# A change to a kernel

A Trainium2 kernel in raw Bass. Each change is traced through the code before it is run; then its result is given, and at the end why.

## The inputs

The reference program's inputs, by name, type and shape:

~~~text
L0_attn_x: float32 [8, 1024, 256]
L0_attn_W_in: float32 [768, 256]
L0_attn_W_out: float32 [256, 256]
L0_ffn_routing_W: float32 [8, 256]
L0_ffn_expert_bias: float32 [8]
L0_ffn_sW1: float32 [256, 128]
L0_ffn_sb1: float32 [128]
L0_ffn_sW2: float32 [128, 256]
L0_ffn_sb2: float32 [256]
L0_ffn_rW1: float32 [8, 256, 128]
L0_ffn_rb1: float32 [8, 128]
L0_ffn_rW2: float32 [8, 128, 256]
L0_ffn_rb2: float32 [8, 256]
L0_c: float32 [8, 256]
L0_wmod: float32 [256, 1536]
~~~

## The kernel

This version passes the check below. Parts that the changes do not touch are left out, as marked.

~~~python
import concourse.bass as bass
from concourse import mybir
from contextlib import ExitStack
import numpy as np
B, S, D = 8, 1024, 256
P = 128
KD = D // P
H, DH = 16, 16
E = 8
NE = E + 1
HID = 4 * D // E
CT = 512
NT = CT // P
CB = S // CT
# ... lines 15 to 19 left out
QS = 32
SPL = 2 * (3 * E + 1)
LQ = 2 * QS
# ... lines 23 to 66 left out
def build(nc, x_d, w_in_d, w_out_d, rout_d, ebias_d, sw1_d, sb1_d, sw2_d, sb2_d,
          rw1_d, rb1_d, rw2_d, rb2_d, c_d, wmod_d, const_d, out_d):
    f32, f32r, bf16 = mybir.dt.float32, mybir.dt.float32r, mybir.dt.bfloat16
    ALU = mybir.AluOpType
    ACT = mybir.ActivationFunctionType
    AX = mybir.AxisListType
    EPS_LN, EPS_DEN = 1e-5, 1e-7
    ctx = ExitStack()
    with ctx:
        def sb(name, shape, dt=f32):
            return ctx.enter_context(nc.sbuf_tensor(name, shape, dt))
        def sem(name):
            return ctx.enter_context(nc.semaphore(name))
        const = sb("const", [P, sum(CONSTS.values()) - CONSTS["cfsel"]])
        cv, at = {}, 0
        for k, n in CONSTS.items():
            if k != "cfsel":
                cv[k] = const[:, at:at + n]
                at += n
        ident = cv["ident"]
        before = cv["before"].unsqueeze(1).to_broadcast([P, NT, E * E])
        after = cv["after"].unsqueeze(1).to_broadcast([P, NT, E * E])
        PC = ("-half", "half", "one", "eps", "1/D") + tuple(range(15, 0, -2))
        pool_c = sb("pool_c", [P, len(PC)])
        cfsel = sb("cfsel", [SPL // 2, E, P], bf16)
        winH = sb("winH", [P, KD, 3 * D], f32r)
# ... lines 93 to 101 stand in the diff
        mods = sb("mods", [P, 4, KD, B])
        gates = sb("gates", [P, 2, D])
        gate_rows = nc.dram_tensor("gate_rows", [B, 2 * D], f32).ap()
        bqkv = sb("bqkv", [P, 6, B])
        b1 = sb("b1", [P, B, NE])
        b1row = sb("b1row", [P, NE])
        blog = sb("blog", [LQ, B])
        xin = sb("xin", [P, XS, NT, D])
        x1 = sb("x1", [P, 2, NT, D])
        ntok = sb("ntok", [P, NT, D])
        stats = sb("stats", [P, 2, NT, 6])
        ms = sb("ms", [P, 2, 12, NT])
        n1H = sb("n1H", [P, KD, CT], f32r)
        n1L = sb("n1L", [P, KD, CT], f32r)
        n2H = sb("n2H", [P, 2, KD, CT], f32r)
        n2L = sb("n2L", [P, 2, KD, CT], f32r)
        NF = 18
        feat = sb("feat", [P, NF, KD, CT])
        K0, K1, Q0, Q1, V0, KS, KT3, KA, KT5, QSQ, QT3, QA, QT5, W = range(14)
        attn = feat[:, W + 1]
        gated = feat[:, W + 3].rearrange("p h (t d) -> p h t d", t=2)
        carry = sb("carry", [P, ND, KD])
        zero = sb("zero", [P, 1])
        prod = sb("prod", [P, CT])
        kcarry = sb("kcarry", [P, 1])
        denom = sb("denom", [P, 2, P])
        logT = sb("logT", [P, CT])
        route = sb("route", [P, 10, NT * E])
        L_, NEG, U, MX, RC, Z, Z2, PL, AC, CF = range(10)
        DN, SP = Z, RC
        pair = prod.rearrange("p (g t e j) -> p g t e j", g=2, t=NT, e=E)
        rank = route[:, L_]
        part = sb("part", [P, 2, NT, E], bf16)
        rest = sb("rest", [P, NT, E])
        split = sb("split", [P, NT, P])
        cfR = sb("cfR", [SPL, CT], f32r)
# ... lines 138 to 145 stand in the diff
        def tmp(n):
            v = flat[:, used[0]:used[0] + n]
            used[0] += n
            return v
        win_rows = tmp(6 * D).rearrange("p (m d) -> p m d", m=6)
# ... lines 151 to 157 stand in the diff
        rt_rows = tmp(D)
        gsign, gneg, gabs, gfull = tmp(2 * D), tmp(2 * D), tmp(2 * D), tmp(2 * D)
        assert used[0] <= NF * KD * CT
        late, at_late = hid.rearrange("p g t -> p (g t)"), [0]
        def tmp_late(n):
            v = late[:, at_late[0]:at_late[0] + n]
            at_late[0] += n
            return v
        w1f = [tmp_late(KD * HID).rearrange("p (k h) -> p k h", k=KD)] \
            + [x1[:, e // (E // 2), e % (E // 2)].rearrange("p (k h) -> p k h", k=KD) for e in range(E)]
        w1f_routed = x1.rearrange("p s t (k h) -> p (s t) k h", k=KD)
        cfself = fin.rearrange("p t d -> p (t d)")
        b1_rows, b1T, eb = tmp_late(HID), tmp_late(NE), tmp_late(1)
        rtF = tmp_late(KD * QS).rearrange("p (k e) -> p k e", k=KD)
        r2f, r2h, r2l = tmp_late(D), tmp_late(D), tmp_late(D)
        assert at_late[0] <= NG * CT and NT * D == KD * HID * (E // 2) and E * P == NT * D
        tr = [ctx.enter_context(nc.psum_tensor(f"tr{k}", [P, CT], f32)) for k in range(2)]
        ring = [ctx.enter_context(nc.psum_tensor(f"ring{k}", [P, CT], f32)) for k in range(2)]
        cfb = ctx.enter_context(nc.psum_tensor("cfb", [P, CT], f32))
        misc = ctx.enter_context(nc.psum_tensor("misc", [P, CT], f32))
        acc = [ctx.enter_context(nc.psum_tensor(f"acc{k}", [P, 2, D], f32)) for k in range(2)]
        x_loaded = [sem(f"x_loaded{p}") for p in range(CB)]
        stored = [sem(f"stored{p}") for p in range(CB)]
        stats_ready = [sem(f"stats{n}_ready") for n in range(2)]
# ... lines 182 to 185 left out
        high_ready = [sem(f"high{n}_ready") for n in range(2)]
        low_ready = [sem(f"low{n}_ready") for n in range(2)]
        ring_filled, ring_copied = sem("ring_filled"), sem("ring_copied")
        clipped = sem("clipped")
        squares = sem("squares")
        even_scaled = sem("q_even_scaled")
        odd_ready = sem("odd_ready")
        weighted = sem("values_weighted")
        weighted5 = sem("values_weighted_order_5")
        scanned = sem("prefix_sums")
        carried, kcarried = sem("carried"), sem("head_sums_carried")
        products = sem("order_products")
        added = sem("orders_added")
        numerator = sem("numerator")
        summed = sem("head_sums")
        ksum_ready, prod_ready = sem("key_prefix_sums"), sem("denominator_products")
        den_ready, den_eps, den_inv = sem("denominators"), sem("denominators_eps"), sem("denominators_inverse")
        inv_spread = sem("inverse_spread")
        attn_ready = sem("attention_ready")
        projected = sem("projected")
        gated_ready = sem("gated")
        x1_ready = sem("x1_ready")
        logits_ready, logT_ready, log_tok = sem("logits"), sem("logits_copied"), sem("logits_by_token")
        log_parts = sem("logit_parts")
        exp_ready, inv2_ready = sem("exp_ready"), sem("inverse_of_2_plus_u")
        score_steps, rank_steps = sem("score_steps"), sem("rank_steps")
# ... lines 212 to 218 stand in the diff
        late_products, late_biases, late_weights = (sem(f"late_{n}") for n in ("bias_products", "biases", "weights"))
        b1_row = sem("expert_biases_of_row")
        gate_loaded = [sem("ga_loaded"), sem("gb_loaded")]
        x_v = x_d.rearrange("b (c t p) d -> b c p t d", c=CB, p=P)
        o_v = out_d.rearrange("b (c t p) d -> b c p t d", c=CB, p=P)
        ALL = dict(norm=True, qkv=True, attn=True, second=True, ffn=True)
        def some(*names):
            return {k: k in names for k in ALL}
        FIRST = [(0, 0, some("norm", "qkv", "attn")), (0, 1, some("norm", "qkv", "attn", "second"))]
        LAST = [(B - 1, 0, some("qkv", "attn", "second", "ffn")), (B - 1, 1, some("attn", "second", "ffn")),
# ... lines 229 to 235 stand in the diff
            return i + (p + n) // CB, (p + n) % CB
        def ring_of(i, p, st):
            names = [u for u in RING if st["ffn" if u[0] == "e" else "qkv"]]
            if st["ffn"]:
                n = USES * CB * i + USES * p - 12
                if isinstance(i, int) and i == B:
                    n = USES * (B * CB - 1) - 12 + NE * (p + 1)
                bank = n % 2 if isinstance(i, int) else p % 2
            else:
                n, bank = 6 * (1 + number(i, p)), 0
            return {u: (n + k, (bank + k) % 2) for k, u in enumerate(names)}
        HALVES = ["k0", "k1", "q0", "q1", "v0", "v1"]
        CHUNK0 = {u: (k, k % 2) for k, u in enumerate(HALVES)}
        def ge(eng, s, value):
            if not isinstance(value, int) or value > 0:
                eng.wait_ge(s, value)
        def xin_of(i, p):
            if isinstance(i, int):
                return xin[:, CB * (i % 2) + p]
            return xin[:, bass.ds(CB * (i % 2) + p, 1)].rearrange("p a t d -> p (a t) d")
        def col(t, i):
            return t[:, i:i + 1] if isinstance(i, int) else t[:, bass.ds(i, 1)]
        def gate(which):
            return gates[:, which:which + 1].to_broadcast([P, 2, D])
# ... lines 260 to 264 left out
        def inv_std(pool, n, i, p):
# ... lines 266 to 271 left out
            nc.gpsimd.tensor_tensor(t(1), m0, m1, ALU.subtract).then_inc(mv_steps[n], 1)
# ... lines 273 to 276 left out
            nc.gpsimd.tensor_tensor(t(5), t(2), k_("1/D", NT), ALU.mult).then_inc(mv_steps[n], 1)
# ... lines 278 to 307 left out
        def normalise_second(dve, i, p):
# ... lines 309 to 311 left out
            for t in range(NT):
                last = nc.vector.tensor_scalar(ntok[:, t], x1[:, p, t], ms[:, 1, 3, t:t + 1], ms[:, 1, 9, t:t + 1],
                                               ALU.subtract, ALU.mult)
# ... lines 315 to 318 left out
        in_win, in_wout, in_small, in_const, in_wmod, in_w1, in_w2, in_r2, in_gates = (
            sem(f"in_{n}") for n in ("win", "wout", "small", "const", "wmod", "w1", "w2", "r2", "gate_rows"))
        s_tr = sem("setup_transposed")
        s_silu, s_scT = sem("setup_silu"), sem("setup_scT")
        s_hi, s_mods, s_modps, s_gps, s_g1, s_g2 = (sem(f"setup_{n}") for n in (
# ... lines 324 to 326 left out
        with nc.Block() as block:
            @block.sync
            def _(sp):
# ... lines 330 to 332 left out
                sp.dma_start(b1_rows[1:NE, :], rb1_d).then_inc(in_small, 16)
# ... lines 334 to 336 left out
                    load(sp, 0, p)
                sp.dma_start(wmod, wmod_d.rearrange("(k p) n -> p k n", p=P)).then_inc(in_wmod, 16)
                sp.dma_start(wout_rows, w_out_d.rearrange("(m p) d -> p m d", p=P)).then_inc(in_wout, 16)
                sp.dma_start(w1f[0], sw1_d.rearrange("(k p) h -> p k h", p=P)).then_inc(in_w1, 16)
                sp.dma_start(w1f_routed.rearrange("p e k h -> p (e k) h"),
                             rw1_d.rearrange("e (k p) h -> p (e k) h", p=P)).then_inc(in_w1, 16)
                sp.wait_ge(s_g2, 1)
                sp.dma_start(gate_rows, gfull[0:B, :]).then_inc(in_gates, 16)
                sp.wait_ge(in_gates, 16)
            @block.gpsimd
            def _(pool):
                for n, what in enumerate(PC):
                    value = {"-half": -0.5, "half": 0.5, "one": 1.0, "eps": EPS_LN, "1/D": 1.0 / D}.get(what) or 2.0 / what
                    nc.gpsimd.memset(pool_c[:, n:n + 1], value).then_inc(s_pow, 1)
                nc.gpsimd.memset(split[:, :, :], 1.0).then_inc(s_pow, 1)
                nc.gpsimd.memset(zero[:, :], 0.0).then_inc(s_pow, 1)
                nc.gpsimd.memset(logT[:, :], 0.0).then_inc(s_pow, 1)
                nc.gpsimd.memset(rtF, 0.0).then_inc(s_pow, 1)
                nc.gpsimd.memset(blog[:, :], 0.0).then_inc(s_pow, 1)
                pool.wait_ge(s_pow, len(PC) + 5)
                for p in range(CB):
                    inv_std(pool, 0, 0, p)
            @block.scalar
# ... lines 360 to 370 stand in the diff
                        act.dma_start(r2f[r + copy * E:r + (copy + 1) * E, :], rb2_d).then_inc(in_r2, 16)
                    act.dma_start(r2f[r + 3 * E:r + 3 * E + 1, :],
                                  sb2_d.rearrange("(a d) -> a d", a=1)).then_inc(in_r2, 16)
                act.wait_ge(in_small, 5 * 16)
                nc.scalar.activation(silu_c[0:B, :], c_rows[0:B, :], ACT.Silu).then_inc(s_silu, 1)
                for m in range(6):
                    act.wait_ge(s_tr, 2 + m)
                    for k in range(KD):
                        last = nc.scalar.activation(winT[:, k, m * P:(m + 1) * P], ring[m % 2][:, k * P:(k + 1) * P],
                                                    ACT.Copy, scale=0.25 if m < 4 else 1.0)
                    last.then_inc(s_winT, 1)
                act.wait_ge(s_winT, 6)
                nc.scalar.activation(winH[:, :, :], winT, ACT.Copy).then_inc(s_hi, 1)
                for m in range(2):
                    act.wait_ge(s_tr, 8 + m)
                    for k in range(KD):
                        last = nc.scalar.activation(wo[:, k, m * P:(m + 1) * P], ring[m % 2][:, k * P:(k + 1) * P],
                                                    ACT.Copy)
                    last.then_inc(s_wo, 1)
                normalise_first(act, 0, 0)
# ... lines 391 to 398 stand in the diff
                dve.wait_ge(s_tr, 1)
                nc.vector.tensor_copy(scT, tr[0][:, 0:KD * B].rearrange("p (k b) -> p k b", k=KD)).then_inc(s_scT, 1)
                dve.wait_ge(s_pow, len(PC) + 5)
                nc.vector.tensor_copy(rtF[:, :, 0:E], tr[0][:, 64:64 + KD * E].rearrange("p (k e) -> p k e", k=KD)).then_inc(s_rtT, 1)
                nc.vector.tensor_copy(b1T, tr[0][:, 128:128 + NE]).then_inc(s_b1T, 1)
                dve.wait_ge(s_rtT, 1)
                nc.vector.tensor_copy(rt[:, :, 0], rtF).then_inc(s_rtT, 1)
                dve.wait_ge(s_rtT, 2)
                nc.vector.tensor_tensor(rt[:, :, 1], rtF, rt[:, :, 0].bitcast(f32), ALU.subtract).then_inc(s_rtT, 1)
                token_stats(dve, 0, 0, 0)
                token_stats(dve, 0, 0, 1)
                dve.wait_ge(s_hi, 1)
                nc.vector.tensor_tensor(winL[:, :, :], winT, winH[:, :, :].bitcast(f32), ALU.subtract)
                dve.wait_ge(s_modps, 1)
                mp = misc[:, 0:4 * KD * B].rearrange("p (v k b) -> p v k b", v=4, k=KD)
                for v in range(4):
                    last = nc.vector.tensor_scalar(mods[:, v], mp[:, v], float(v % 2), None, ALU.add)
                last.then_inc(s_mods, 1)
                dve.wait_ge(s_gps, 1)
                g = acc[0][0:B].rearrange("p g d -> p (g d)")
                nc.vector.tensor_scalar(gsign[0:B], g, 0.0, 2.0, ALU.is_ge, ALU.mult).then_inc(s_g1, 1)
                nc.vector.tensor_scalar(gneg[0:B], g, -1.0, 0.25, ALU.mult, ALU.max).then_inc(s_g1, 1)
                dve.wait_ge(s_g1, 2)
                nc.vector.tensor_tensor(gabs[0:B], g, gneg[0:B], ALU.max).then_inc(s_g1, 1)
# ... lines 423 to 430 stand in the diff
            def _(pe):
                pe.wait_ge(in_const, 32)
                pe.wait_ge(in_small, 5 * 16)
                pe.wait_ge(s_silu, 1)
                for k in range(KD):
                    nc.tensor.transpose(tr[0][:, k * B:(k + 1) * B], silu_c[0:B, k * P:(k + 1) * P], ident[0:B, 0:B])
                    nc.tensor.transpose(tr[0][:, 64 + k * E:64 + (k + 1) * E], rt_rows[0:E, k * P:(k + 1) * P],
                                        ident[0:E, 0:E])
                nc.tensor.transpose(tr[0][:, 128:128 + NE], b1_rows[0:NE, :], ident[0:NE, 0:NE]).then_inc(s_tr, 1)
                pe.wait_ge(in_win, 16)
                for m in range(6):
                    if m >= 2:
                        pe.wait_ge(s_winT, m - 1)
                    for k in range(KD):
                        last = nc.tensor.transpose(ring[m % 2][:, k * P:(k + 1) * P], win_rows[:, m, k * P:(k + 1) * P],
                                                   ident)
                    last.then_inc(s_tr, 1)
                pe.wait_ge(in_wout, 16)
                for m in range(2):
                    pe.wait_ge(s_winT, 5 + m)
                    for k in range(KD):
                        last = nc.tensor.transpose(ring[m % 2][:, k * P:(k + 1) * P], wout_rows[:, m, k * P:(k + 1) * P],
                                                   ident)
# ... lines 454 to 456 left out
                for v, col in enumerate((0, 1, 3, 4)):
                    for ch in range(KD):
                        o = (v * KD + ch) * B
                        for k in range(KD):
                            last = nc.tensor.matmul(misc[:, o:o + B], wmod[:, k, col * D + ch * P:col * D + (ch + 1) * P],
                                                    scT[:, k], start=(k == 0), stop=(k == KD - 1))
                last.then_inc(s_modps, 1)
                gcols = wmod.rearrange("p k (s n) -> p k s n", s=2)[:, :, :, 2 * D:3 * D]
                for k in range(KD):
                    last = nc.tensor.matmul(acc[0][0:B], scT[:, k], gcols[:, k], start=(k == 0), stop=(k == KD - 1))
# ... lines 467 to 478 left out
        def _(sp):
# ... lines 480 to 482 left out
            def load_gate(i, which):
                sp.dma_start(gates[:, which], gate_rows[i, which * D:(which + 1) * D].partition_broadcast(P)) \
# ... lines 485 to 511 left out
        def _(pool):
# ... lines 513 to 544 left out
            def split_weights(i, p):
# ... lines 546 to 558 left out
                then(g.tensor_tensor(rest[:, :, :], cf, part[:, 0], ALU.subtract))
                copy(part[:, 1], rest[:, :, :])
                then(g.tensor_tensor(split[:, :, 2 * E:3 * E], rest[:, :, :], part[:, 1], ALU.subtract))
# ... lines 562 to 572 left out
            def step(i, p, st):
# ... lines 574 to 585 left out
                if st["ffn"]:
# ... lines 587 to 595 left out
        def _(act):
            a = nc.scalar
            def highs(n, i, p):
                c = number(i, p)
                for k in range(KD):
                    act.wait_ge(transposed[n], 2 * c + k + 1)
                    out = n1H[:, k] if n == 0 else n2H[:, p, k]
                    a.activation(out, tr[k][:, :], ACT.Copy,
                                 scale=col(mods[:, 2 * n + 1, k], i)).then_inc(high_ready[n], 1)
            def copy_qkv(i, p, use, half):
                at, bank = use[half]
# ... lines 607 to 611 left out
                a.activation(feat[:, (K0 + p, Q0 + p, V0)[m // 2], m % 2], ring[bank][:, :], ACT.Identity,
                             bias=col(bqkv[:, (2, 3, 0, 1, 4, 5)[m]], i)).then_inc(ring_copied, 1)
# ... lines 614 to 617 left out
                    act.wait_ge(clipped, 2 * c + q + 1)
                    if q == 0:
                        ge(act, summed, 2 * c)
                        ge(act, products, ND * c)
                    a.activation(f(s), f(x), ACT.Square).then_inc(squares, 1)
                else:
                    act.wait_ge(squares, 6 * c + 3 * q + 1)
                    a.activation(f((qa, qb)[which - 1]), f(s), ACT.Square,
                                 bias=cv["biases"][:, which - 1:which]).then_inc(squares, 1)
            def scale_even(i, p):
                c = number(i, p)
                act.wait_ge(squares, 6 * c + 6)
                act.wait_ge(odd_ready, 4 * c + 3)
                a.activation(f(QSQ), f(QSQ), ACT.Copy, scale=GAMMA[1], bias=-0.5 * GAMMA[1]).then_inc(even_scaled, 1)
                a.activation(f(QA), f(QA), ACT.Copy, scale=GAMMA[3], bias=-0.125 * GAMMA[3]).then_inc(even_scaled, 1)
            def row_biases(i, use):
                if use:
                    act.wait_ge(ring_copied, use["e8"][0] + 1)
                a.activation(b1row[:, :], b1[:, i] if isinstance(i, int) else b1[:, bass.ds(i, 1)].rearrange("p a e -> p (a e)"),
                             ACT.Copy).then_inc(b1_row, 1)
            def hidden(i, p, use, e):
                at, bank = use[f"e{e}"]
                act.wait_ge(ring_filled, at + 1)
                if e == 0 and p == 0:
# ... lines 642 to 653 stand in the diff
                ge(act, log_tok, c)
                a.activation(logT[0:LQ, :], misc[0:LQ, :], ACT.Identity, bias=col(blog, i)).then_inc(logT_ready, 1)
            def exps(i, p):
                c = number(i, p)
                act.wait_ge(log_parts, 3 * c + 2)
                ge(act, score_steps, NSCORE * c)
                a.activation(route[:, U], route[:, NEG], ACT.Exp).then_inc(exp_ready, 1)
            def combine_rows(i, p):
                c = number(i, p)
                act.wait_ge(split_T, c + 1)
                a.activation(cfB[:, :], misc[0:SPL // 2, :], ACT.Copy).then_inc(cf_ready, 1)
                a.activation(cfR[:, :], misc[0:SPL, :], ACT.Copy).then_inc(cf_ready, 1)
            def step(i, p, st):
                use = ring_of(i, p, st)
                nxt, prev, exp = later(i, p, 1), later(i, p, -1), later(i, p, -2)
                qkv, attn_, second, ffn = st["qkv"], st["attn"], st["second"], st["ffn"]
# ... lines 670 to 684 stand in the diff
                if attn_:
                    scale_even(i, p)
# ... lines 687 to 693 stand in the diff
                if second:
                    copy_logits(*prev)
                if st["norm"]:
                    normalise_first(act, *later(i, p, 2))
# ... lines 698 to 709 stand in the diff
                        for which in range(3):
                            square(*nxt, q, which)
                if p == 1 and (not isinstance(i, int) or i < B):
                    row_biases(i, use if ffn else None)
                if second:
                    combine_rows(*prev)
            highs(0, 0, 0)
            normalise_first(act, 0, 1)
            for half in HALVES:
                copy_qkv(0, 0, CHUNK0, half)
            for q in range(2):
                for which in range(3):
                    square(0, 0, q, which)
            for i, p, st in FIRST:
                if number(i, p) == 1:
                    act.wait_ge(late_biases, 2)
                step(i, p, st)
            with act.Fori(1, B - 1) as i:
                for p in range(CB):
                    step(i, p, ALL)
            for i, p, st in LAST:
                step(i, p, st)
        @block.vector
        def _(dve):
            v = nc.vector
            def lows(n, i, p):
                c = number(i, p)
                for k in range(KD):
# ... lines 738 to 740 left out
                    v.scalar_tensor_tensor(out=out, in0=tr[k][:, :], scalar=col(mods[:, 2 * n + 1, k], i),
                                           in1=hi.bitcast(f32), op0=ALU.mult, op1=ALU.subtract).then_inc(low_ready[n], 1)
            def clip(i, p, use, q):
                dve.wait_ge(ring_copied, use[("k1", "q1")[q]][0] + 1)
# ... lines 745 to 771 left out
            def prefix(i, p, j):
# ... lines 773 to 780 left out
                for h in range(KD):
                    last = v.tensor_tensor_scan(feat[:, W + n, h], zero[:, 0:1].to_broadcast([P, CT]), feat[:, W + n, h],
                                                carry[:, n, h:h + 1] if p else 0.0, ALU.add, ALU.add)
                last.then_inc(scanned, 1)
            def carry_over(i, p):
                if p == 0:
                    dve.wait_ge(scanned, ND * number(i, p) + ND)
                    v.tensor_copy(carry[:, :, :], feat[:, W:W + ND, :, CT - 1]).then_inc(carried, 1)
# ... lines 789 to 803 left out
            def den_key_sums(i, p):
# ... lines 805 to 809 left out
                v.tensor_tensor_scan(prod[:, :], cv["kshift"].to_broadcast([P, CT]), tr[0][:, :],
                                     kcarry[:, :] if p else 0.0, ALU.add, ALU.add).then_inc(ksum_ready, 1)
            def den_products(i, p):
# ... lines 813 to 815 left out
                if p == 0:
                    v.tensor_copy(kcarry[:, :], prod[:, CT - 1:CT]).then_inc(kcarried, 1)
# ... lines 818 to 851 left out
            def logit_parts(i, p):
# ... lines 853 to 856 left out
                terms = misc.rearrange("p (t q e) -> p t e q", t=NT, q=P // QS)[:, :, 0:E, 0:LQ // QS]
                v.tensor_reduce(route[:, L_].rearrange("p (t e) -> p t e", t=NT), terms, AX.X, ALU.add).then_inc(log_parts, 1)
# ... lines 859 to 870 left out
                at = NRANK * c
                dve.wait_ge(score_steps, NSCORE * c + NSCORE)
                s = route[:, AC].rearrange("p (t e) -> p t e", t=NT)
                others = s.unsqueeze(2).to_broadcast([P, NT, E, E])
                own = s.unsqueeze(3).to_broadcast([P, NT, E, E])
                v.tensor_tensor(pair[:, 0], others, own, ALU.is_ge).then_inc(rank_steps, 1)
                v.tensor_tensor(pair[:, 1], others, own, ALU.is_gt).then_inc(rank_steps, 1)
                dve.wait_ge(rank_steps, at + 1)
                g0, g1 = (pair[:, k].rearrange("p t e j -> p t (e j)") for k in range(2))
                v.tensor_tensor(g0, g0, before, ALU.mult).then_inc(rank_steps, 1)
                dve.wait_ge(rank_steps, at + 2)
                v.tensor_tensor(g1, g1, after, ALU.mult).then_inc(rank_steps, 1)
                dve.wait_ge(rank_steps, at + 4)
                v.tensor_tensor(pair[:, 0], pair[:, 0], pair[:, 1], ALU.add).then_inc(rank_steps, 1)
                dve.wait_ge(rank_steps, at + 5)
                v.tensor_reduce(rank, pair[:, 0].rearrange("p t e j -> p (t e) j"), AX.X,
                                ALU.add).then_inc(rank_steps, 1)
                dve.wait_ge(rank_steps, at + 6)
                ge(dve, split_steps, NSPLIT * c)
                v.scalar_tensor_tensor(out=route[:, CF], in0=rank, scalar=2.0, in1=route[:, AC],
                                       op0=ALU.is_lt, op1=ALU.mult).then_inc(rank_steps, 1)
            def weigh_hidden(i, p, use, e):
                c = number(i, p)
# ... lines 894 to 902 stand in the diff
                dve.wait_ge(gate_loaded[1], 16 * (i + 1))
                ge(dve, stored[1 - p], 16 * (i + p))
                for h in range(2):
                    v.tensor_tensor(fin[:, 2 * h:2 * h + 2], acc[h][:, :, :], gate(1), ALU.mult).then_inc(ffn_gated, 1)
            def step(i, p, st):
                use = ring_of(i, p, st)
                nxt, prev, exp, after2 = later(i, p, 1), later(i, p, -1), later(i, p, -2), later(i, p, 2)
                norm, qkv, attn_, second, ffn = (st[k] for k in ("norm", "qkv", "attn", "second", "ffn"))
# ... lines 911 to 924 stand in the diff
                    weigh(i, p, 0)
                expert(1)
                if attn_:
                    weigh(i, p, 1)
                    weigh(i, p, 2)
                if second:
                    normalise_second(dve, *prev)
                if attn_:
                    weigh(i, p, 3)
# ... lines 934 to 940 stand in the diff
                    prefix(i, p, 0)
                    prefix(i, p, 1)
                expert(3)
                if attn_:
                    prefix(i, p, 2)
                if qkv:
                    clip(*nxt, use, 0)
                    clip(*nxt, use, 1)
                if second:
                    logit_parts(*prev)
                if attn_:
                    den_key_sums(i, p)
                    prefix(i, p, 3)
                    den_products(i, p)
                if second:
                    inverse2(*prev)
# ... lines 957 to 963 stand in the diff
                    order_product(i, p, 1)
                    order_product(i, p, 2)
                expert(5)
                if attn_:
                    order_product(i, p, 3)
                    invert(i, p)
# ... lines 970 to 976 stand in the diff
                expert(8)
                if attn_:
                    finish_numerator(i, p)
                    divide(i, p)
                if ffn:
                    output(*exp)
                if qkv:
                    odd(*nxt, 0)
                    odd(*nxt, 1)
            def low_weights():
                nc.vector.tensor_tensor(w1L[:, 0], w1f[0], w1H[:, 0].bitcast(f32), ALU.subtract).then_inc(late_weights, 1)
                nc.vector.tensor_tensor(w1L[:, 1:NE], w1f_routed, w1H[:, 1:NE].bitcast(f32),
                                        ALU.subtract).then_inc(late_weights, 1)
                dve.wait_ge(in_r2, 8 * 16)
                nc.vector.tensor_copy(r2[:, :], r2f[0:SPL, :]).then_inc(s_r2, 1)
                dve.wait_ge(s_r2, 1)
                nc.vector.tensor_tensor(r2l[0:SPL, :], r2f[0:SPL, :], r2[:, :].bitcast(f32), ALU.subtract).then_inc(s_r2, 1)
                nc.vector.tensor_scalar(r2h[0:SPL, :], r2[:, :].bitcast(f32), cv["rowmask"][0:SPL, 0:1], None,
                                        ALU.mult).then_inc(s_r2, 1)
                dve.wait_ge(s_r2, 3)
                nc.vector.scalar_tensor_tensor(out=r2[:, :], in0=r2l[0:SPL, :], scalar=cv["rowmask"][0:SPL, 1:2],
                                               in1=r2h[0:SPL, :], op0=ALU.mult, op1=ALU.add).then_inc(s_r2, 1)
                nc.vector.tensor_copy(cfsel[:, :, :], cfself[0:SPL // 2, :].rearrange("p (e m) -> p e m", e=E)).then_inc(late_weights, 1)
            def biases_out():
                dve.wait_ge(late_products, 1)
                v.tensor_tensor(b1.rearrange("p b m -> p m b"), cfb[:, 0:NE * B].rearrange("p (m b) -> p m b", m=NE),
                                b1T.unsqueeze(2).to_broadcast([P, NE, B]), ALU.add).then_inc(late_biases, 1)
# ... lines 1004 to 1024 left out
        def _(pe):
            mm = nc.tensor.matmul
# ... lines 1027 to 1037 left out
            def split_product(out, wH, wL, xH, xL):
                terms = [(wH[k], xH[k]) for k in range(KD)] + [(wH[k], xL[k]) for k in range(KD)] \
                    + [(wL[k], xH[k]) for k in range(KD)]
                for n, (w, x) in enumerate(terms):
                    last = mm(out, w, x, start=(n == 0), stop=(n == len(terms) - 1))
                return last
            halves = lambda t: [t[:, k] for k in range(KD)]
            def project(i, p, use, half):
# ... lines 1046 to 1048 left out
                at, bank = use[half]
                ge(pe, ring_copied, at - 1)
# ... lines 1051 to 1054 left out
            def route_logits(i, p):
# ... lines 1056 to 1060 left out
                terms = [(k, x) for k in range(KD) for x in (n2H, n2L)]
                for n, (k, x) in enumerate(terms):
                    last = mm(misc[0:LQ, :], rt[:, k].rearrange("p g e -> p (g e)"), x[:, p, k], start=(n == 0),
                              stop=(n == len(terms) - 1))
# ... lines 1065 to 1071 left out
            def head_sums(i, p, q, behind_second):
# ... lines 1073 to 1083 left out
                for n, h in order:
                    g_, r = ROWS[n, h]
                    last = mm(tr[q][g_ * QS:(g_ + 1) * QS, :],
# ... lines 1087 to 1089 left out
            def denominators(i, p):
# ... lines 1091 to 1093 left out
                for t in range(NT):
                    last = mm(misc[t * QS:(t + 1) * QS, 0:P], cv["densum"],
                              prod[:, t * P:(t + 1) * P], start=True, stop=True)
                last.then_inc(den_ready, 1)
            def spread_inverse(i, p):
                c = number(i, p)
                pe.wait_ge(den_inv, c + 1)
                for k in range(KD):
                    for t in range(NT):
                        last = mm(tr[k][:, t * P:(t + 1) * P], cv["headsel"][:, (t * KD + k) * P:(t * KD + k + 1) * P], denom[:, 1],
                                  start=True, stop=True)
                    last.then_inc(inv_spread, 1)
            def project_out(i, p):
                c = number(i, p)
                pe.wait_ge(attn_ready, 2 * c + 2)
                for t in range(NT):
                    for k in range(KD):
                        last = mm(tr[t // 2][:, (t % 2) * D:(t % 2 + 1) * D], attn[:, k, t * P:(t + 1) * P], wo[:, k],
# ... lines 1112 to 1115 left out
                c = number(i, p)
                pe.wait_ge(split_steps, NSPLIT * c + NSPLIT)
                if behind_attn:
                    pe.wait_ge(den_eps, c + 2)
                else:
                    pe.wait_ge(log_parts, 3 * c + 1)
                for t in range(NT):
                    last = nc.tensor.transpose(misc[:, t * P:(t + 1) * P], split[:, t], ident)
                last.then_inc(split_T, 1)
            def expert_up(i, p, use, e):
                at, bank = use[f"e{e}"]
                pe.wait_ge(ring_copied, at - 1)
                split_product(ring[bank][:, :], halves(w1H[:, e]), halves(w1L[:, e]),
                              halves(n2H[:, p]), halves(n2L[:, p])).then_inc(ring_filled, 1)
            def spread_weights(i, p, e):
                mm(cfb[:, :], cfsel[:, e - 1], cfB[:, :], start=True, stop=True).then_inc(cfb_ready, 1)
            def second_biases(i, p):
                c = number(i, p)
                pe.wait_ge(cf_ready, 2 * c + 2)
                ge(pe, ffn_gated, 2 * c)
                for t in range(NT):
                    mm(acc[t // 2][:, t % 2], cfR[:, t * P:(t + 1) * P], r2[:, :], start=(t % 2 == 0), stop=False,
                       skip_group_check=True)
            def expert_down(i, p, use, e):
# ... lines 1140 to 1156 stand in the diff
                nxt, prev, exp = later(i, p, 1), later(i, p, -1), later(i, p, -2)
                qkv, attn_, second, ffn = st["qkv"], st["attn"], st["second"], st["ffn"]
                def expert(e):
                    if ffn:
                        if e + 2 < NE:
                            expert_up(*exp, use, e + 2)
                        expert_down(*exp, use, e)
                if ffn:
                    expert_up(*exp, use, 0)
                    expert_up(*exp, use, 1)
                    second_biases(*exp)
                if qkv:
                    transposes(0, *nxt)
                if isinstance(i, int) and number(i, p) == 0:
                    bias_products()
                expert(0)
                if qkv:
                    for half in HALVES[:4]:
                        project(*nxt, use, half)
                expert(1)
                if second:
                    transposes(1, *prev, behind_norm=qkv)
                expert(2)
# ... lines 1180 to 1188 left out
                if qkv:
                    project(*nxt, use, "v0")
                    project(*nxt, use, "v1")
                expert(4)
                if attn_:
                    denominators(i, p)
                expert(5)
                if attn_:
                    spread_inverse(i, p)
                expert(6)
                expert(7)
                expert(8)
                if attn_:
                    project_out(i, p)
                if second:
                    combine_by_expert(*prev, attn_)
            def bias_products():
                for e in range(NE):
                    for k in range(KD):
                        mm(cfb[:, e * B:(e + 1) * B], w1f[e][:, k], mods[:, 2, k], start=(k == 0), stop=(k == KD - 1))
                for k in range(KD):
                    last = mm(cfb[0:E, 128:128 + B], rtF[:, k, 0:E], mods[:, 2, k], start=(k == 0), stop=(k == KD - 1))
                last.then_inc(late_products, 1)
            transposes(0, 0, 0)
            for half in HALVES:
                project(0, 0, CHUNK0, half)
            for i, p, st in FIRST:
                step(i, p, st)
            pe.wait_ge(late_weights, 3)
            pe.wait_ge(s_r2, 4)
            for p in range(CB):
                step(1, p, ALL)
            with pe.Fori(2, B - 1) as i:
                for p in range(CB):
                    step(i, p, ALL)
            for i, p, st in LAST:
                step(i, p, st)
_INS = ['L0_attn_x', 'L0_attn_W_in', 'L0_attn_W_out', 'L0_ffn_routing_W', 'L0_ffn_expert_bias', 'L0_ffn_sW1',
        'L0_ffn_sb1', 'L0_ffn_sW2', 'L0_ffn_sb2', 'L0_ffn_rW1', 'L0_ffn_rb1', 'L0_ffn_rW2', 'L0_ffn_rb2', 'L0_c',
        'L0_wmod']
def kernel(**inputs):
    import concourse.bacc as _bacc
    from concourse.bass_utils import run_bass_kernel_spmd as _run
    nc = _bacc.Bacc("TRN2", target_bir_lowering=False, num_devices=1)
    arrays, args = {}, []
    for name in _INS:
        a = np.ascontiguousarray(inputs[name])
        arrays[f"in_{name}"] = a
        args.append(nc.dram_tensor(f"in_{name}", a.shape, mybir.dt.from_np(a.dtype), kind="ExternalInput").ap())
    a = constants()
    arrays["in_constants"] = a
    args.append(nc.dram_tensor("in_constants", a.shape, mybir.dt.float32, kind="ExternalInput").ap())
    args.append(nc.dram_tensor("out", (B, S, D), mybir.dt.float32, kind="ExternalOutput").ap())
    build(nc, *args)
    r = _run(nc, [arrays], core_ids=[0])
    return r.results[0]["out"]
~~~

## The check

Each version is built for the chip and then run in the instruction-level simulator with its race detector on. The run must end, and the outputs must be finite and agree with the reference within bounds. A version can fail by a data race, a semaphore race, a deadlock, NaN or inf, wrong values, a read of memory that it has not written, or a refusal by the build. The simulator fills memory that was never written with NaN and refuses most reads of bytes that still belong to an earlier tile.

## Change 1, to the kernel above

~~~diff
--- before.py
+++ after.py
@@ -93,9 +93,7 @@
         winL = sb("winL", [P, KD, 3 * D], f32r)
         w1H = sb("w1H", [P, NE, KD, HID], f32r)
         w1L = sb("w1L", [P, NE, KD, HID], f32r)
-        w2 = sb("w2", [P, E // 2 + 1, D])
-        w2H = sb("w2H", [P, E // 2, D], f32r)
-        w2L = sb("w2L", [P, E // 2, D], f32r)
+        w2 = sb("w2", [P, NE, D])
         wo = sb("wo", [P, KD, D])
         rt = sb("rt", [P, KD, 2, QS], f32r)
         r2 = sb("r2", [SPL, D], f32r)
@@ -138,8 +136,6 @@
         cfB = sb("cfB", [SPL // 2, CT], bf16)
         NG = 3
         hid = sb("hid", [P, NG, CT])
-        hidH = sb("hidH", [P, CT], f32r)
-        hidL = sb("hidL", [P, CT], f32r)
         fin = sb("fin", [P, NT, D])
         flat = feat[:, :, :, :].rearrange("p n h t -> p (n h t)")
         used = [0]
@@ -151,7 +147,6 @@
         winT = tmp(KD * 3 * D).rearrange("p (k e) -> p k e", k=KD)
         wout_rows = tmp(2 * D).rearrange("p (m d) -> p m d", m=2)
         wmod = tmp(KD * 6 * D).rearrange("p (k n) -> p k n", k=KD)
-        w2f = tmp(E // 2 * D).rearrange("p (e d) -> p e d", e=E // 2)
         c_rows = tmp(D)
         silu_c = tmp(D)
         scT = tmp(KD * B).rearrange("p (k b) -> p k b", k=KD)
@@ -212,7 +207,6 @@
         split_steps = sem("split_steps")
         split_T, cf_ready = sem("combine_transposed"), sem("combine_rows")
         cfb_ready, hidw_ready = sem("combine_spread"), sem("hidden_weighted")
-        hidH_ready, hidL_ready = sem("hidden_high"), sem("hidden_low")
         expert_done = sem("expert_done")
         ffn_gated, fin_ready = sem("ffn_gated"), sem("output_ready")
         NSCORE, NRANK, NSPLIT, NMV = 19, 7, 7, (11, 9)
@@ -229,7 +223,6 @@
                 (B, 0, some("second", "ffn")), (B, 1, some("ffn"))]
         RING = ["e0", "e1", "e2", "k0", "k1", "q0", "q1", "e3", "e4", "e5", "v0", "v1", "e6", "e7", "e8"]
         USES = len(RING)
-        SPLIT = range(0, E, 2)
         def number(i, p):
             return CB * i + p
         def later(i, p, n):
@@ -360,11 +353,8 @@
             def _(act):
                 act.dma_start(const[:, :], const_d[:, 0:at]).then_inc(in_const, 16)
                 act.dma_start(cfself, const_d[:, at:at + E * P]).then_inc(in_const, 16)
-                rw2 = rw2_d.rearrange("(a o) h d -> h o a d", o=2)
-                act.dma_start(w2f[:, 0], sw2_d).then_inc(in_w2, 16)
-                act.dma_start(w2f[:, 1:E // 2], rw2[:, 1, 0:E // 2 - 1]).then_inc(in_w2, 16)
-                act.dma_start(w2[:, 0:E // 2], rw2[:, 0]).then_inc(in_w2, 16)
-                act.dma_start(w2[:, E // 2], rw2_d[E - 1]).then_inc(in_w2, 16)
+                act.dma_start(w2[:, 0], sw2_d).then_inc(in_w2, 16)
+                act.dma_start(w2[:, 1:NE], rw2_d.rearrange("e h d -> h e d")).then_inc(in_w2, 16)
                 for half in range(2):
                     r = half * (SPL // 2)
                     for copy in range(3):
@@ -391,8 +381,6 @@
                 act.wait_ge(in_w1, 32)
                 nc.scalar.activation(w1H[:, 0], w1f[0], ACT.Copy)
                 nc.scalar.activation(w1H[:, 1:NE], w1f_routed, ACT.Copy).then_inc(s_hi, 1)
-                act.wait_ge(in_w2, 64)
-                nc.scalar.activation(w2H[:, :, :], w2f, ACT.Copy).then_inc(s_hi, 1)
                 act.wait_ge(s_wo, 2)
             @block.vector
             def _(dve):
@@ -423,8 +411,6 @@
                 dve.wait_ge(s_g1, 3)
                 nc.vector.scalar_tensor_tensor(out=gfull[0:B], in0=gsign[0:B], scalar=-1.0, in1=gabs[0:B],
                                                op0=ALU.add, op1=ALU.mult).then_inc(s_g2, 1)
-                dve.wait_ge(s_hi, 3)
-                nc.vector.tensor_tensor(w2L[:, :, :], w2f, w2H[:, :, :].bitcast(f32), ALU.subtract)
                 dve.wait_ge(s_bias, 1)
                 nc.vector.tensor_copy(bqkv[:, :, :], misc[:, 128:128 + 6 * B].rearrange("p (m b) -> p m b", m=6))
             @block.tensor
@@ -642,12 +628,6 @@
                     act.wait_ge(b1_row, i + 1)
                 a.activation(hid[:, e % NG], ring[bank][:, :], ACT.Silu,
                              bias=b1row[:, e:e + 1]).then_inc(ring_copied, 1)
-            def hidden_high(i, p, use, e):
-                if e == 0:
-                    act.wait_ge(ring_copied, use["e0"][0] + 1)
-                else:
-                    act.wait_ge(hidw_ready, E * number(i, p) + e)
-                a.activation(hidH[:, :], hid[:, e % NG], ACT.Copy).then_inc(hidH_ready, 1)
             def copy_logits(i, p):
                 c = number(i, p)
                 act.wait_ge(logits_ready, c + 1)
@@ -670,15 +650,11 @@
                 def silu(e):
                     if ffn:
                         hidden(*exp, use, e)
-                def high(e):
-                    if ffn:
-                        hidden_high(*exp, use, e)
                 def copy(half):
                     if qkv:
                         copy_qkv(*nxt, use, half)
                 silu(0)
                 silu(1)
-                high(0)
                 if qkv:
                     highs(0, *nxt)
                 silu(2)
@@ -687,7 +663,6 @@
                 for half in HALVES[:4]:
                     copy(half)
                 silu(3)
-                high(2)
                 if second:
                     highs(1, *prev)
                 silu(4)
@@ -698,12 +673,10 @@
                 if second:
                     exps(*prev)
                 silu(5)
-                high(4)
                 copy("v0")
                 copy("v1")
                 silu(6)
                 silu(7)
-                high(6)
                 silu(8)
                 if qkv:
                     for q in range(2):
@@ -894,9 +867,6 @@
                 dve.wait_ge(ring_copied, use[f"e{e}"][0] + 1)
                 dve.wait_ge(cfb_ready, E * c + e)
                 v.tensor_tensor(hid[:, e % NG], hid[:, e % NG], cfb[:, :], ALU.mult).then_inc(hidw_ready, 1)
-            def hidden_low(i, p, e):
-                dve.wait_ge(hidH_ready, len(SPLIT) * number(i, p) + e // 2 + 1)
-                v.tensor_tensor(hidL[:, :], hid[:, e % NG], hidH[:, :].bitcast(f32), ALU.subtract).then_inc(hidL_ready, 1)
             def output(i, p):
                 c = number(i, p)
                 dve.wait_ge(expert_done, NE * c + NE)
@@ -911,14 +881,10 @@
                 def expert(e):
                     if ffn:
                         weigh_hidden(*exp, use, e)
-                def low(e):
-                    if ffn:
-                        hidden_low(*exp, e)
                 if second:
                     residual(*prev)
                 if second:
                     token_stats(dve, 1, *prev)
-                low(0)
                 if qkv:
                     lows(0, *nxt)
                 if attn_:
@@ -934,7 +900,6 @@
                 expert(2)
                 if norm:
                     token_stats(dve, 0, *after2)
-                low(2)
                 if second:
                     lows(1, *prev)
                 if attn_:
@@ -957,7 +922,6 @@
                 expert(4)
                 if attn_:
                     prefix(i, p, 4)
-                low(4)
                 if attn_:
                     carry_over(i, p)
                     order_product(i, p, 0)
@@ -970,7 +934,6 @@
                 expert(6)
                 if attn_:
                     order_product(i, p, 4)
-                low(6)
                 if second:
                     choose(*prev)
                 expert(7)
@@ -1140,17 +1103,13 @@
                 c = number(i, p)
                 if e:
                     pe.wait_ge(hidw_ready, E * c + e)
+                else:
+                    pe.wait_ge(ring_copied, use["e0"][0] + 1)
                 if e < E:
                     spread_weights(i, p, e + 1)
-                if e in SPLIT:
-                    pe.wait_ge(hidL_ready, len(SPLIT) * c + e // 2 + 1)
-                    terms = ((hidH, w2H), (hidH, w2L), (hidL, w2H))
-                else:
-                    terms = ((hid[:, e % NG], w2),)
                 for t in range(NT):
-                    for x, w in terms:
-                        last = mm(acc[t // 2][:, t % 2], x[:, t * P:(t + 1) * P], w[:, e // 2], start=False,
-                                  stop=(e == E), skip_group_check=True)
+                    last = mm(acc[t // 2][:, t % 2], hid[:, e % NG, t * P:(t + 1) * P], w2[:, e], start=False,
+                              stop=(e == E), skip_group_check=True)
                 last.then_inc(expert_done, 1)
             def step(i, p, st):
                 use = ring_of(i, p, st)
~~~

### Trace

**Step 1. Hunks in order.**
- Allocation: `w2` grows from 5 to 9 slots of [P, D] fp32; `w2H`, `w2L`, `hidH` and `hidL` go.
- Scratch: `w2f` leaves `flat`, so `c_rows` and later scratch move down.
- Semaphores: `hidH_ready`, `hidL_ready` and the range `SPLIT` go.
- Setup loads on the ACT queue: four DMAs into `w2f`/`w2` become two into `w2`, each adding 16 to `in_w2`.
- Setup ACT: `act.wait_ge(in_w2, 64)` and the `w2H` copy, with its `s_hi` increment, go.
- Setup DVE: `dve.wait_ge(s_hi, 3)` and the `w2L` subtraction go.
- ACT main: `hidden_high` and four `high` calls go.
- DVE main: `hidden_low` and four `low` calls go.
- PE `expert_down`: one fp32 matmul per token block replaces the three-term form; index `e // 2` becomes `e`; expert 0 gains a wait on `ring_copied`.

**Step 2. Shapes and space.** HID = 4*256/8 = 128 = P. `sw2_d` is [128, 256] and fits `w2[:, 0]`; `rw2_d.rearrange("e h d -> h e d")` is [128, 8, 256] and fits `w2[:, 1:NE]`. Per partition the old weights took 5+4+4 = 13 slots of 1 KiB, the new take 9; `hidH` and `hidL` give back 4 KiB more. Space shrinks, and the scratch bound `used[0] <= NF * KD * CT` only loosens.

**Step 3. Which weight meets which expert?** Expert 0 reads `w2[:, 0]`, the shared one. Expert 1 reads slot 1 = rw2[0]; expert 4 reads slot 4 = rw2[3]; expert 8 reads slot 8 = rw2[7]. Formerly expert 1 read slot 0 = rw2[0] and expert 8 read slot 4 = rw2[E-1]. The mapping is preserved. `spread_weights` still uses `cfsel[:, e - 1]`. Values are not misassigned.

**Step 4. Are the operands legal?** `hid` and `w2` are both plain fp32 in SBUF, K = 128 partitions, M = 128, N = 256. The output `acc[t // 2][:, t % 2]` is 256 fp32 columns, half of a 2 KiB bank. Each `acc` is [P, 2, 256] fp32, one bank.

**Step 5. Accumulation bits.** `second_biases` writes t=0 with start=True, which clears the bank, then t=1 with start=False, which overwrites because its columns are clear. Likewise t=2 and t=3. `expert_down` then adds with start=False, and stop at e == 8. One term instead of three changes no flag. Full fp32 products should not worsen precision.

**Step 6. Is hid[0] ready for expert 0?** The first expert step is (1, 0): `n` = 15*2*1 + 0 - 12 = 18, so e0 has index 18. Before it come 6 uses from CHUNK0, 6 at step (0,0) and 6 at step (0,1), 18 in all. PE waits for 19, and `hidden` increments `ring_copied` to 19 on the Silu that writes `hid[:, 0]`. At (4,1), n = 120+15-12 = 123, wait 124. At (8,1), n = 225-12+18 = 231, wait 232; (7,1) starts at 213 and has 9 uses, (8,0) starts at 222. The counts agree, and the wait precedes the read.

**Step 7. Routed experts.** For e = 1..8 PE waits `hidw_ready` at 8c+e, which `weigh_hidden` raises after its in-place multiply. At step (1,0), `exp` is chunk 0, so the values are 1..8; for chunk 15 they are 121..128. DVE increments exactly 8 per chunk. Reuse of `hid[:, e % 3]` by a later Silu depends on waits inside left-out lines near `hidden`. Dropping the ACT and DVE readers removes users of the slot, while PE still raises `expert_done` after its last matmul.

**Step 8. Does cfb lose protection?** For e=0, `spread_weights(1)` writes `cfb`. Its last DVE reader was expert 8 of the previous chunk, and PE passed `hidw_ready` 8c before that chunk's last matmuls. The deleted `hidL_ready` wait stood after this write, so it never guarded it. For e=1, PE waits `hidw_ready` 8c+1 before writing `cfb` for expert 2.

**Step 9. Is anything still waiting for a removed count?** No printed line waits on `hidH_ready` or `hidL_ready`. `s_hi` now ends at 2; the printed remaining wait is `dve.wait_ge(s_hi, 1)`. `w1H` readers run after the setup block. Left-out setup lines could name `s_hi` or `in_w2`, but they are not printed.

**Step 10. Who makes the w2 load complete before PE reads it?** The writers are the two ACT-queue DMAs with `.then_inc(in_w2, 16)`, together bringing the semaphore to 32. The only printed wait on it was `act.wait_ge(in_w2, 64)`; it covered both the `w2f` copy and, across the end of the setup block, PE's later reads of `w2`. It is deleted and no printed line waits for 32. PE's route to expert 0 at step (1,0) is `late_weights` 3, `s_r2` 4, `cf_ready`, `ring_copied` 19. These rest on `in_w1` and `in_r2`, not `in_w2`.

**Step 11. Does another DMA's completion cover it?** `in_r2` DMAs are issued after `w2` on the same ACT queue, and DVE waits `in_r2` 8*16 before raising `s_r2`. The Trainium skill's DMA page, under "Two DMAs through the same engine are not ordered", says that only a transfer's full completion increment shows that it has landed. So `s_r2` 4 does not show that all of `w2` has landed: the `in_r2` loads fill 8 rows or one, so they use fewer DMA engines than the 128-row `w2` loads.

**Step 12. Does the block's end cover it?** The block joins engines. The setup ends SP with an explicit `sp.wait_ge(in_gates, 16)`, and other loads have explicit waits (`in_const`, `in_small`, `in_win`, `in_wout`, `in_w1`). ACT reaching the block's end shows that it issued the DMA, not that the DMA completed. In time the load is likely long finished, so values may well be right, yet nothing orders the writes to `w2[:, 0]` before the PE read at step (1,0).

**Step 13. Weighing.** Shapes, indices, PSUM flags, hid handoff and counts hold. The fault that printed lines show is the vanished `in_w2` wait: a DMA write of `w2` and a PE read with no ordering edge, first met at expert 0 of step (1,0). Finite wrong values would rank below it, since the race detector needs no bad timing. A left-out wait on `in_w2` would alter this, but none is visible. The forecast is a data race on `w2`.

Verdict before the run: it fails with a data race (chance of passing: 13 in 100).

### Result

The version failed with a data race.

~~~text
RaceCondition: Single-core race (core 0)
READ(w2) without proper synchronization with prior op WRITE(w2) that updates in_w2 to 16, but this READ only waited on in_w2 >= 0. The prior op is SDMA packets on HWDGE queue of Activation (qActDynamicHW) engines 0,1,2,3,4,5,6,7,8,9,10,11,12,13,14,15 (#2 on engine 0).
Prior Instruction I-129 : ACT DMACopy out=[dt.float32@w2_set:[[2304, 128], [1, 256]]] in=[dt.float32@in_L0_ffn_sW2_set:[[256, 128], [1, 256]]] queue=qActDynamicHW mode=Copy oob_is_err=True cce_op=AluOpType.bypass single_packet=False ant_dge_precooked=True  update:S[in_w2]+=16
Current Instruction I-4025 :  PE Matmult out=[dt.float32@acc0_set:[[512, 128], [1, 256]]] in=[dt.float32@w2_set:[[2304, 128], [1, 256]], dt.float32@hid_set:[[1536, 128], [1, 128]]] start_tensor_calc=False stop_tensor_calc=False tile_size=(128, 128) tile_position=(0, 0) 
~~~

## Trying a fix

Step 10 found this: I-129 is the `sw2_d` load raising `in_w2` to 16, and I-4025 is PE's `w2` read, which only waited on `in_w2 >= 0`. PE must wait for 32, covering the `rw2_d` load too, before step (1, 0), its first reader.

~~~diff
--- before.py
+++ after.py
@@ -1176,4 +1176,5 @@
             pe.wait_ge(late_weights, 3)
             pe.wait_ge(s_r2, 4)
+            pe.wait_ge(in_w2, 32)
             for p in range(CB):
                 step(1, p, ALL)
~~~

Two loads add 16 each, so 32 is reached only when both have landed, and no printed line adds more. Steps in `FIRST` run no expert, so the wait precedes every read of `w2`, and PE order carries it into the loop. It cannot deadlock, because both loads are issued in setup. The remaining risk is a second race: left-out lines may have leaned on the removed `hidL_ready` or `hidw_ready` waits. Chance of passing: 85 in 100.

The patched version passed the check.

The patch cures the fault: the run confirms that a wait for 32 on PE orders both loads before every read of `w2`; the patched version was not run on a chip. Nothing of the change is given up, but PE work early in step (1, 0) that needs no `w2` waits too. `act.wait_ge(in_w2, 32)` before `act.wait_ge(s_wo, 2)` in setup would restore the old kind of cover. No run tested that place.

## Why change 1 failed

The rule is that a read of bytes that a DMA writes has to be ordered after that DMA's completion, which its full completion count shows; the Trainium skill's page on DMA bandwidth and descriptors agrees. Before the change, the setup wait in front of the `w2H` copy protected the later reads across the block's end. On a chip the order is equally missing, so stale weights are possible, though the load is issued long before; not run.

The trace in hindsight. The forecast was right. Step 10 decided it, and Step 11 closed the tempting cover through `in_r2`. Step 7 is wrong to place the reuse of `hid[:, e % 3]` in left-out lines: the whole of `hidden` is printed, and its wait on `ring_filled` gives the order, since PE issues `expert_up` for an expert after `expert_down` for the expert three earlier, the last user of that slot. Steps 9 and 13 left open an unseen wait on `in_w2`; the message settles that for the reported read. Step 12's view of the block's end rested on inference and is borne out for this DMA. The patched version's pass leaves no reported fault in the new matmuls.

To carry over. When an edit removes a wait on a DMA's semaphore, list every buffer whose DMA raises that semaphore and find, for each later reader, a remaining wait for the full count, on the reader's own engine or on another engine whose wait is ordered before the read.
